# A change to a kernel

A Trainium2 kernel in raw Bass. Each change is traced through the code before it is run; then its result is given, and at the end why.

## The inputs

From the reference program:

~~~python
kernel_name = 'mk_gnn_preln_d4_gnn_r16_0a44e4'
~~~

The reference program's inputs, by name, type and shape:

~~~text
x: float32 [6250, 128]
src: int32 [200000]
dst: int32 [200000]
edge_type_8: int32 [200000]
edge_weight1: float32 [200000, 1]
L0_gnn_W: float32 [128, 256]
L0_gnn_b: float32 [128]
L1_gnn_W1: float32 [128, 128]
L1_gnn_b1: float32 [128]
L1_gnn_W2: float32 [128, 1]
L1_gnn_b2: float32 [1]
L1_gnn_W4: float32 [128, 128]
L1_gnn_b4: float32 [128]
L2_gnn_Wp: float32 [128, 128]
L2_gnn_bp: float32 [128]
L2_gnn_Wl: float32 [128, 128]
L2_gnn_bl: float32 [128]
L2_gnn_Wr: float32 [128, 128]
L3_gnn_weight: float32 [8, 128, 128]
L3_gnn_loop_weight: float32 [128, 128]
~~~

## The kernel

This version passes the check below. Parts that the changes do not touch are left out, as marked.

~~~python
import concourse.bass as bass
from concourse import mybir
from concourse.alu_op_type import AluOpType as ALU
from contextlib import ExitStack
import itertools
ACT = mybir.ActivationFunctionType
AXX = mybir.AxisListType.X
F32, I32, U32, BF16 = mybir.dt.float32, mybir.dt.int32, mybir.dt.uint32, mybir.dt.bfloat16
P = 128
TPG = 4
WIN = 64
CH = 4
NSLOT = 10
HP_SLOT = 7
HP_FIRST = 5
H3_SLOT = 5
NONE = 4
NONE_F = 3
PACK = 2
PACK_SHARE = 1168 / 1563
FIRST_SHARE = 880 / 1563
# ... lines 22 to 27 stand in the diff
MULTIPLY_STEP = 7
EARLY = 2
NQS = 3
NSR = 4
# ... lines 32 to 35 left out
        self.handle, self.value = handle, 0
    def up(self, by=1):
        self.value += by
        return self.value
def gnn_program(nc, ins, out):
    x_in = ins["x"]
    n_nodes, d = x_in.shape
    n_edges = ins["src"].shape[0]
    n_rel = ins["L3_gnn_weight"].shape[0]
    assert d == P
    nb = -(-n_nodes // P)
    npad = nb * P
    nt = -(-n_edges // P)
    ng = -(-nt // TPG)
    nr = -(-nt // P)
    npt = int(PACK_SHARE * nt + 1e-6) // TPG * TPG
    npg = npt // TPG
# ... lines 53 to 64 left out
    npg0 = npt0 // TPG
    bundle_of = {k: u for u, members in enumerate(bundles) for k in members}
    width_of = [bundle_w[bundle_of[k]] for k in range(npk)]
    place_of = [(k - bundles[bundle_of[k]][0]) * width_of[k] for k in range(npk)]
# ... lines 69 to 78 stand in the diff
    g_forms = [len(members) for members in g_bundles]
    chunks = [(c, min(CH, nb - c)) for c in range(0, nb, CH)]
    ready_at = [next((v for v, members in enumerate(g_bundles)
# ... lines 82 to 99 left out
    bundles3 = [list(range(k, min(len(packs3), k + per3))) for k in range(0, len(packs3), per3)]
    w3 = WIN3 * n_rel
# ... lines 102 to 104 left out
    with ExitStack() as ctx:
        def sb(name, shape, dt=F32):
            return ctx.enter_context(nc.sbuf_tensor(name, shape, dt))
        def sem(name):
            return Sem(ctx.enter_context(nc.semaphore(name)))
# ... lines 110 to 113 left out
        tab_pb = dram("tab_pb", (npad, P))
        tab_rel = dram("tab_rel", (npad * n_rel, P))
        dst_flat = dram("dst_flat", (nr * P * P,))
        parked = [dram("parked_rel", (P, nr * P), U32), dram("parked_wt", (P, nr * P))]
# ... lines 118 to 122 left out
        acc = sb("acc", [P, 2, npad])
# ... lines 124 to 126 left out
        spare = sb("rows", [P, HP_FIRST * hp_words])
        assert NSLOT * TPG * P <= HP_FIRST * hp_words
        rows = spare[:, 0:NSLOT * TPG * P].rearrange("p (a b c) -> p a b c", b=TPG, c=P)
        h3_words = TPG * H3 // 2
        rows_h3 = [spare[:, k * h3_words:(k + 1) * h3_words].bitcast(BF16).rearrange("p (t f) -> p t f", f=H3)
                   for k in range(H3_SLOT)]
# ... lines 133 to 139 stand in the diff
        win_node = sb("win_node", [P, ng])
        base_bint = sb("base_bint", [1, len(bundles) + len(g_bundles)], I32)
        col_node = sb("col_node", [P, len(bundles)])
        place = sb("place", [P, 2, P])
        third = sb("third", [P, nb * H3 // 2])
# ... lines 145 to 160 left out
        idx_rel = third[:, 0:rblk].bitcast(U32)
        wt = third[:, rblk:2 * rblk]
        wrel = third[:, 2 * rblk:2 * rblk + n_rel * P]
# ... lines 164 to 169 stand in the diff
        weights3 = acc[:, 1, :].rearrange("p (q c) -> p q c", c=SLOTS3 * n_rel)
        tmp_words = sb("tmp", [P, 4 * CH * P])
        tmp = tmp_words[:, :].rearrange("p (s b f) -> p s b f", s=4, f=P)
# ... lines 173 to 179 left out
        at = NSR * P // 2 + n_late
        iota_late = tmp_words[:, at:at + n_key // 2].bitcast(mybir.dt.int16)
        pairs_late = tmp_words[:, at + n_key // 2:at + 3 * (n_key // 2)].bitcast(BF16).rearrange("p (s k) -> p s k", s=2)
        idx_late = tmp_words[:, at + n_key // 2:at + n_key // 2 + n_late].bitcast(U32)
        assert at + 3 * (n_key // 2) <= 4 * CH * P
        turned_words = sb("turned_words", [P, max(2 * CH * P + nt3, NQS * n_key // 2)])
# ... lines 186 to 198 stand in the diff
        sum3 = wsum[:, 0:P]
        out3 = gsum[0:SLOTS3, 0:P]
        oneh = sb("oneh", [P, NONE_F, TPG, P])
# ... lines 202 to 217 left out
        ones = sb("ones", [P, P])
        iota_b = sb("iota_b", [P, P])
# ... lines 220 to 234 left out
        ps = [ctx.enter_context(nc.psum_tensor(f"ps{i}", [P, 512], F32)) for i in range(8)]
# ... lines 236 to 238 left out
        far3_banks = ps[5:8]
# ... lines 240 to 249 left out
        s_h = sem("s_h")
# ... lines 251 to 253 left out
        s_node = sem("s_node")
        s_relu = sem("s_relu")
        s_tab = [sem(f"s_tab{i}") for i in range(3)]
        s_tabh = sem("s_tabh")
        s_zero = sem("s_zero")
        s_row = [sem(f"s_row{i}") for i in range(max(NSLOT, HP_SLOT))]
        s_one = sem("s_one")
        s_onecol = sem("s_onecol")
        s_scat = sem("s_scat")
        s_add = sem("s_add")
# ... lines 264 to 283 left out
        s_key3 = sem("s_key3")
        s_key3T = sem("s_key3T")
# ... lines 286 to 291 left out
        s_sum3 = sem("s_sum3")
        s_rels3 = sem("s_rels3")
        s_out3 = sem("s_out3")
        s_place3 = sem("s_place3")
        s_put3 = sem("s_put3")
# ... lines 297 to 302 stand in the diff
        s_lo = sem("s_lo")
        s_park = sem("s_park")
        s_late = sem("s_late")
# ... lines 306 to 308 left out
        gen_sems = [{k: ctx.enter_context(nc.semaphore(f"g{layer}_{k}")) for k in
# ... lines 310 to 314 left out
        f_src, f_dst, f_rel = (scratch[:, i * rblk:(i + 1) * rblk] for i in range(4, 7))
# ... lines 316 to 319 left out
        tail = full_tiles - body
# ... lines 321 to 336 left out
        tiles = [min(TPG, nt - g * TPG) for g in range(ng)]
# ... lines 338 to 342 left out
        def rows_of(tab, c, m):
            return tab[c * P:(c + m) * P, :].rearrange("(b p) f -> p b f", p=P)
        plan = []
        bank_free, bank_held = {}, set()
        turn_at = {"bank": 0, "first": 0, "of": 6}
# ... lines 348 to 366 left out
        def node_up(count=1):
            return s_node.up(count)
        def x_up(c, count=1):
# ... lines 370 to 413 left out
        n_nmr = {}
# ... lines 415 to 421 left out
        def plan_pre(layer, i, c, m, early=False):
            if c not in n_nmr:
                yield from plan_stats(layer, i, c, m)
            h_at[c] = s_h.up()
            plan.append(("ln_h", dict(layer=layer, i=i, c=c, m=m, nmr=n_nmr[c], x=x_now.get(c, 0), tr=h_tr.get(c, 0),
# ... lines 427 to 433 stand in the diff
            plan_turn(c, m, slot)
            yield
            if layer == 1:
                k, free = take_bank()
# ... lines 438 to 441 left out
                plan.append(("p_out", dict(c=c, m=m, slot=slot, bank=k, mm=mm, stage=stage_free.get(slot, 0), relu=r,
                                           node=node_up())))
                give_bank(k, s_relu, r)
                stage_free[slot] = s_tab[slot].up(16 * 2)
            elif layer == 2:
                k, free = take_bank()
# ... lines 448 to 549 left out
        def plan_chunk(layer, i, c, m, added=0, gen=0, early=False):
# ... lines 551 to 553 left out
        def rounds(chains):
            chains, running = list(chains), []
            while chains or running:
                if chains:
                    running.append(chains.pop(0))
                running = [r for r in running if next(r, "end") != "end"]
                yield
# ... lines 561 to 563 left out
        def plan_edges_in():
# ... lines 565 to 567 left out
            for v in range(len(edge_maps)):
                for b0 in range(0, nr, CH):
                    k, free = take_bank()
# ... lines 571 to 583 left out
        win["total"] = s_prepT.up()
        win["all"] = s_prep.up()
# ... lines 586 to 599 stand in the diff
                    return
                sl = g % slots
                n_row[g] = s_row[sl].up(16 * tiles[g])
                plan.append(("gather", dict(layer=layer, g=g, slot=sl, free=slot_free.get(sl))))
# ... lines 604 to 607 left out
            n_group, n_gturn, n_gadd = {}, {}, {}
            tails, far_tails = [], {}
            def scatter(g):
                v = g_bundle_of[g]
                n_scat[g] = s_scat.up()
                slot_free[g % slots] = (s_scat, n_scat[g])
                first, last = g == g_bundles[v][0], g == g_bundles[v][-1]
                banks = 3 if layer == 3 else 2
                if first:
# ... lines 617 to 623 stand in the diff
            def finish_far(v, scat):
                st = dict(layer=layer, v=v, sums=sums, scat=scat, lo=s_glo.up(), free=n_gturn.get(v - 1, 0))
# ... lines 626 to 717 left out
            def plan_dense3():
# ... lines 719 to 721 left out
                def finish(u):
                    width = len(bundles3[u]) * w3
                    st = dict(u=u, width=width, slots=width // n_rel, cev=s_cev3.value, mult=s_mult3.up(), sum=s_sum3.up(),
                              rels=s_rels3.up(), out=s_out3.up(), place=s_place3.up(), put=s_put3.up(), sum_free=n_sum.get(u - 1, 0),
                              rels_free=n_rels.get(u - 1, 0), out_free=n_out.get(u - 1, 0), put_free=n_put.get(u - 1, 0),
                              put2=n_put.get(u - 2, 0), add_free=n_add.get(u - 1, 0))
                    n_mult[u], n_sum[u], n_rels[u], n_out[u], n_put[u] = (st[k] for k in ("mult", "sum", "rels", "out", "put"))
                    for q0 in range(0, nb, MULTIPLY_STEP):
                        plan.append(("mult3", dict(st, q0=q0, q1=min(nb, q0 + MULTIPLY_STEP))))
                        yield MULTIPLY_STEP * 400.0
                    for part in ("sum3", "rels3", "out3", "put3"):
                        plan.append((part, st))
                        yield 2000.0 if part == "rels3" else 0.0
                    plan.append(("add3", dict(u=u, put=n_put[u], add=s_add.value)))
                    n_add[u] = s_add.up()
                    yield 0.0
                for i in range(nt3 + NQ3 - 1):
# ... lines 739 to 745 stand in the diff
                        u, (t0, n) = k // per3, packs3[k]
                        n_cnt3[t] = s_count3.up()
                        plan.append(("count3", dict(i=t, pair=n_pair3[t], bank=2 * (k % 2), half=half, start=t == t0,
                                                    stop=t == t0 + n - 1, free=n_cev3.get(k - 2, 0) if t == t0 else 0)))
                        cost = 1700.0 + next(running, 0.0)
                        if t == t0 + n - 1:
                            n_cev3[k] = s_cev3.up()
                            plan.append(("evict3", dict(place=(k % per3) * w3, bank=2 * (k % 2), half=half, done=n_cnt3[t],
                                                        mult=n_mult.get(u - 1, 0) if k % per3 == 0 else 0)))
# ... lines 755 to 795 left out
            if layer == 0:
                for g in range(g0, min(g0 + 2, ng)):
# ... lines 798 to 803 stand in the diff
            if layer == 1:
                steps = ((1, expand), (4, scatter), (2, hidden), (2, gates), (0, gather), (0, fetch_window), (3, onehot),
# ... lines 806 to 818 left out
            by_pack = [(r, i, c, m) for (i, (c, m)), r in zip(enumerate(chunks), chunk_at) if layer == 2 and r is not None]
            running, first_bundle = [], g_bundle_of[g0]
# ... lines 821 to 827 stand in the diff
                for behind, step in steps:
                    if 0 <= turn - behind < ng - g0:
                        step(g0 + turn - behind)
                free = not dense3_left and next(self_steps, "end") == "end"
                for waiting, n_ready in ((by_group, first_bundle + len(n_gadd)), (by_pack, len(n_added))):
                    if free and waiting and len(running) < (0, 1, 2, 2)[layer] and n_ready >= waiting[0][0]:
                        _, i, c, m = waiting.pop(0)
# ... lines 835 to 871 left out
        def plan_general(layer, sums, g0):
            plan.append(("general", dict(layer=layer, sums=sums, g0=g0, add=s_add.value, gen=s_gen.up(),
                                         tab=[s.value for s in s_tab])))
        for layer in range(4):
            plan_edges(layer)
# ... lines 877 to 889 stand in the diff
                    chains += [plan_split(2, c, m, split_ready[c]) for c, m in chunks if c in taken]
                interleave(chains)
# ... lines 892 to 895 left out
        gen_one = rows[:, 3, :, :]
        gen_pd = rows[:, 5, :, :]
# ... lines 898 to 904 stand in the diff
            with e.Fori(lo, hi) as g:
                cols = bass.ds(g * TPG, TPG)
                rel, node = dst_rel[:, cols], win_node[:, bass.ds(g, 1)]
# ... lines 908 to 912 left out
                e.drain()
# ... lines 914 to 917 left out
                e.drain()
# ... lines 919 to 987 left out
        def sync_program(sp):
# ... lines 989 to 1008 left out
            for kind, st in plan:
# ... lines 1010 to 1032 left out
                                 ).then_inc(s_cld[u % 2].handle, 16)
                elif kind == "keys3":
# ... lines 1035 to 1040 stand in the diff
                    sp.dma_start(idx_rel, parked[0][:, :]).then_inc(s_late.handle, 16)
                    sp.dma_start(wt, parked[1][:, :]).then_inc(s_late.handle, 16)
                    sp.dma_start(wrel.rearrange("p (r o) -> p r o", r=n_rel),
                                 ins["L3_gnn_weight"].rearrange("r i o -> i r o")).then_inc(s_late.handle, 16)
                elif kind == "ln_h" and st["layer"] == 1:
# ... lines 1046 to 1051 stand in the diff
                    n = (H3, 0, 3 * P)[st["layer"]]
                    sp.dma_start(rows_of(tab_h3[st["layer"] // 2], c, m), h3[:, c:c + m, 0:n]).then_inc(s_tabh.handle, 16)
                elif kind == "p_out":
                    c, m, slot = st["c"], st["m"], st["slot"]
                    sp.wait_ge(s_relu.handle, st["relu"])
                    sp.dma_start(rows_of(tab_hp[:, 0:P], c, m), stage[:, slot, 0:m, :]).then_inc(s_tab[slot].handle, 16)
                    sp.wait_ge(s_node.handle, st["node"])
                    sp.dma_start(rows_of(tab_pb, c, m), stage2[:, slot, 0:m, :]).then_inc(s_tab[slot].handle, 16)
                elif kind == "rel":
                    b, sl = st["b"], st["sl"]
                    rel_rows = tab_rel.rearrange("(n r) f -> n (r f)", r=n_rel)
                    sp.wait_ge(s_relu.handle, st["relu"])
                    sp.wait_ge(s_node.handle, st["node"])
                    sp.dma_start(rel_rows[b * P:(b + 1) * P, :], stage_rel[:, sl, :]).then_inc(s_tab[sl].handle, 16)
                elif kind == "edges_begin" and st["layer"] == 2:
                    sp.wait_ge(s_tabh.handle, st["tabh"])
# ... lines 1068 to 1099 left out
        def gpsimd_program(pool):
# ... lines 1101 to 1112 left out
            for kind, st in plan:
                if kind == "windows":
                    pool.wait_ge(s_prep.handle, st["start"])
                elif kind == "edges_begin":
                    pool.wait_ge(s_tabh.handle, st["tabh"])
                    for k in range(3):
                        if st["tab"][k]:
                            pool.wait_ge(s_tab[k].handle, st["tab"][k])
                    if st["layer"] == 2:
                        pool.wait_ge(s_lo.handle, st["lo"])
                    elif st["layer"] == 3:
                        pool.wait_ge(s_late.handle, s_late.value)
                elif kind == "gather":
                    g = st["g"]
                    table, idx = tables[st["layer"]]
                    sl = st["slot"]
                    to = (rows_h3, rows_hp, rows_h3, rows_at)[st["layer"]][sl]
                    n = table.shape[1]
                    if st["free"]:
                        pool.wait_ge(st["free"][0].handle, st["free"][1])
                    for t in range(tiles[g]):
# ... lines 1134 to 1139 stand in the diff
                    pool.iota(iota_late, [[1, n_key]], base=0, channel_multiplier=0).then_inc(s_iota_late.handle, 1)
                elif kind == "late":
# ... lines 1142 to 1144 left out
                elif kind == "clear":
                    pool.wait_ge(s_prep.handle, st["all"])
                    pool.memset(acc[:, :, :], 0.0).then_inc(s_zero.handle, 1)
                elif kind == "post_mm" and st["layer"] == 0:
# ... lines 1149 to 1152 left out
                    pool.memset(acc[:, 0:2, c * P:(c + m) * P], 0.0).then_inc(s_zero.handle, 1)
                elif kind == "general":
                    flag = outside_flag(pool, st["layer"])
# ... lines 1156 to 1159 left out
        def scalar_program(act):
# ... lines 1161 to 1166 left out
            for kind, st in plan:
# ... lines 1168 to 1278 left out
                elif kind == "sum3":
                    act.wait_ge(s_mult3.handle, st["mult"])
                    if st["rels_free"]:
                        act.wait_ge(s_rels3.handle, st["rels_free"])
                    act.copy(sum3[:, 0:st["width"]], ps[4][:, 0:st["width"]]).then_inc(s_sum3.handle, 1)
                elif kind == "out3":
# ... lines 1285 to 1287 left out
                    act.copy(out3[0:st["slots"], :], ps[4][0:st["slots"], P:2 * P]).then_inc(s_out3.handle, 1)
                elif kind == "far_out":
                    n_part = P + 1 if st["sums"] == 2 else P
                    act.wait_ge(s_scat.handle, st["scat"])
                    if st["free"]:
# ... lines 1293 to 1298 stand in the diff
                    act.wait_ge(s_hid.handle, st["hid"])
                    if st["gate"]:
# ... lines 1301 to 1306 left out
                    if st["one"]:
                        act.wait_ge(s_one.handle, st["one"])
                    act.activation(gate[:, sl, 0:m], zed[:, sl, 0:m], ACT.Sigmoid, bias=b2[:, 0:1]
                                   ).then_inc(s_gate.handle, 1)
                elif kind == "general" and st["layer"] == 1:
                    flag = outside_flag(act, st["layer"])
                    with act.If(flag):
                        general_scalar(act, st["layer"])
        def vector_program(dve):
# ... lines 1316 to 1324 left out
            for kind, st in plan:
# ... lines 1326 to 1389 left out
                    dve.tensor_copy(stage_rel[:, sl, half:2 * half], node_banks[st["bank"][1]][:, 0:half]
                                    ).then_inc(s_node.handle, 1)
# ... lines 1392 to 1395 left out
                    dve.tensor_copy(to[:, c:c + m], node_banks[st["bank"]][:, 0:m]).then_inc(s_node.handle, 1)
# ... lines 1397 to 1460 left out
                elif kind == "onehot":
                    g = st["g"]
                    m = tiles[g]
                    if st["scat"]:
                        dve.wait_ge(s_scat.handle, st["scat"])
                    if st["layer"] == 1:
                        dve.wait_ge(s_gate.handle, st["gate"])
                    if st["layer"] in (1, 3):
                        for t in range(m):
                            col = g * TPG + t
# ... lines 1471 to 1473 left out
                        last.then_inc(s_one.handle, 1)
                    else:
                        cols = slice(g * TPG, g * TPG + m)
# ... lines 1477 to 1482 stand in the diff
                    i, slot = st["i"], st["i"] % NQ3
                    if st["count"]:
# ... lines 1485 to 1490 stand in the diff
                elif kind == "put3":
                    if st["put2"]:
                        dve.wait_ge(s_put3.handle, st["put2"])
                    n = st["slots"]
                    dve.tensor_scalar(place[0:n, st["u"] % 2, 0:WIN], iota_b[0:n, 0:WIN], col_node3[0:n, st["u"]:st["u"] + 1], None,
                                      ALU.is_equal).then_inc(s_place3.handle, 1)
                elif kind == "add3":
                    u = st["u"]
                    dve.wait_ge(s_put3.handle, st["put"])
                    dve.wait_ge(s_add.handle, st["add"])
                    start = dve.value_load(base3_int[0:1, u:u + 1], min_val=0, max_val=npad - WIN)
                    a = acc[:, 0, bass.ds(start, WIN)]
                    dve.tensor_tensor(out=a, in0=a, in1=ps[4][:, 2 * P:2 * P + WIN], op=ALU.add).then_inc(s_add.handle, 1)
# ... lines 1504 to 1577 left out
                    dve.tensor_tensor(out=v, in0=v, in1=rows_hp[st["slot"]][:, 0:m, 0:P], op=ALU.subtract
                                      ).then_inc(s_diff.handle, 1)
# ... lines 1580 to 1604 left out
        def vector_windows(dve, st):
# ... lines 1606 to 1692 left out
            dve.tensor_tensor(out=key[:, :], in0=key[:, :], in1=f_in, op=ALU.mult).then_inc(s_prep.handle, 1)
            dve.tensor_scalar(gi, gd, 0.0, None, ALU.is_ge).then_inc(s_prep.handle, 1)
            dve.wait_ge(s_prep.handle, n + 4)
            dve.tensor_scalar(key[:, :], key[:, :], 1.0, None, ALU.subtract).then_inc(s_prep.handle, 1)
# ... lines 1697 to 1703 left out
            dve.wait_ge(s_prepT.handle, st["total"])
            dve.tensor_scalar(outside[:, :], ps_t[0][0:1, 0:1], -1.0, float(n_edges + npt * P), ALU.mult, ALU.add
                              ).then_inc(s_prep.handle, 1)
            dve.wait_ge(s_prep.handle, st["all"])
# ... lines 1708 to 1713 stand in the diff
            first_row, first_col = rows3()
            n_packs = len(packs3)
            at = 8 * nt3
# ... lines 1717 to 1722 left out
            dve.drain()
# ... lines 1724 to 1729 left out
            dve.drain()
            for u, members in enumerate(bundles3):
                dve.tensor_scalar(base[:, u:u + 1], pack_abs[:, members[0]:members[0] + 1], float(npad - WIN), None, ALU.min)
            dve.drain()
            for u, members in enumerate(bundles3):
                a, b = members[0], members[-1] + 1
                nodes = first_col[:, u * SLOTS3:u * SLOTS3 + (b - a) * WIN3].rearrange("p (k w) -> p k w", w=WIN3)
                for w in range(WIN3):
# ... lines 1738 to 1743 stand in the diff
            k = t = 0
            for n, end in PACKS3:
# ... lines 1746 to 1749 left out
            dve.drain().then_inc(s_key3.handle, 1)
# ... lines 1751 to 1754 left out
            dve.drain()
# ... lines 1756 to 1758 left out
            dve.wait_ge(s_key3T.handle, st["spread"])
# ... lines 1760 to 1763 left out
            dve.drain()
            dve.tensor_scalar(f_in, f_key, 0.0, None, ALU.is_ge)
            dve.drain()
            dve.scalar_tensor_tensor(out=f_in, in0=f_key, scalar=float(WIN3), in1=f_in, op0=ALU.is_lt, op1=ALU.mult)
            dve.scalar_tensor_tensor(out=f_rel, in0=f_key, scalar=float(n_rel), in1=f_rel, op0=ALU.mult, op1=ALU.add)
            dve.drain()
            dve.scalar_tensor_tensor(out=f_rel, in0=f_blk, scalar=float(w3), in1=f_rel, op0=ALU.mult, op1=ALU.add)
            dve.tensor_reduce(out=n_inside3[:, :], in_=f_in, axis=AXX, op=ALU.add)
            dve.drain()
# ... lines 1773 to 1783 stand in the diff
            v = node_banks[st["bank"]][:, 0:m * P].rearrange("p (b f) -> p b f", f=P)
            dve.wait_ge(s_mm.handle, st["mm"])
            if layer == 0:
                dve.wait_ge(s_h.handle, st["read"])
                dve.tensor_tensor(out=xc, in0=v, in1=xc, op=ALU.add).then_inc(s_node.handle, 1)
                dve.wait_ge(s_node.handle, st["first"])
                dve.tensor_tensor(out=xc, in0=xc, in1=bcast(bias0, m), op=ALU.add).then_inc(s_node.handle, 1)
            elif layer == 1:
# ... lines 1792 to 1795 left out
                dve.wait_ge(s_node.handle, st["first"])
                dve.wait_ge(s_h.handle, st["read"])
# ... lines 1798 to 1845 left out
        def tensor_program(pe):
# ... lines 1847 to 1855 left out
            for kind, st in plan:
# ... lines 1857 to 1916 left out
                elif kind == "post_mm":
# ... lines 1918 to 1920 left out
                    if st["free"]:
                        pe.wait_ge(st["free"][0].handle, st["free"][1])
                    for j in range(m):
                        col = acc[:, 0, (c + j) * P:(c + j + 1) * P]
# ... lines 1925 to 1930 left out
                elif kind == "edges_begin":
                    pe.wait_ge(s_node.handle, st["node"])
# ... lines 1933 to 1935 left out
                        pe.wait_ge(s_lo.handle, st["lo"])
                elif kind == "keys3":
# ... lines 1938 to 1949 stand in the diff
                    pe.wait_ge(s_pair3.handle, st["pair"])
                    if st["free"]:
                        pe.wait_ge(s_cev3.handle, st["free"])
# ... lines 1953 to 1956 left out
                elif kind == "mult3":
                    q0, q1, width = st["q0"], st["q1"], st["width"]
                    if q0 == 0:
                        pe.wait_ge(s_cev3.handle, st["cev"])
                        if st["sum_free"]:
                            pe.wait_ge(s_sum3.handle, st["sum_free"])
                    for q in range(q0, q1):
                        last = pe.matmul(ps[4][:, 0:width], h[:, q, :], weights3[:, q, 0:width], start=q == 0, stop=q == nb - 1)
                    if q1 == nb:
                        last.then_inc(s_mult3.handle, 1)
                elif kind == "rels3":
# ... lines 1968 to 1970 left out
                    by_rel = sum3[:, 0:st["width"]].rearrange("p (c r) -> p c r", r=n_rel)
# ... lines 1972 to 1975 left out
                elif kind == "put3":
                    n = st["slots"]
                    pe.wait_ge(s_place3.handle, st["place"])
                    pe.wait_ge(s_out3.handle, st["out"])
                    if st["add_free"]:
# ... lines 1981 to 1986 stand in the diff
                    pe.wait_ge(s_row[slot].handle, st["row"])
                    if st["first"] and st["add"]:
                        pe.wait_ge(s_add.handle, st["add"])
# ... lines 1990 to 2001 left out
                    last.then_inc(s_scat.handle, 1)
# ... lines 2003 to 2065 left out
                        general_tensor(pe, st["layer"], st["sums"])
# ... lines 2067 to 2091 left out
~~~

## The check

Each version is built for the chip and then run in the instruction-level simulator with its race detector on. The run must end, and the outputs must be finite and agree with the reference within bounds. A version can fail by a data race, a semaphore race, a deadlock, NaN or inf, wrong values, a read of memory that it has not written, or a refusal by the build. The simulator fills memory that was never written with NaN and refuses most reads of bytes that still belong to an earlier tile.

## Change 1, to the kernel above

~~~diff
--- before.py
+++ after.py
@@ -22,6 +22,7 @@
 BUNDLE = 128
 PACKS3 = ((4, 36), (2, 76), (1, 148))
 WIN3, SLOTS3, NQ3 = 2, 16, 3
+HEAD_END, HEAD_WIN, HEAD_SPAN, HEAD_BATCH = 66, 16, 11, 4
 SPAN = 108
 MARGIN = 64
 H3 = 3 * 128 + 4
@@ -69,10 +70,18 @@
     wmax = max(bundle_w)
     nt3 = PACKS3[-1][1]
     ng3 = nt3 // TPG
+    heads = []
+    while not heads or heads[-1][-1] < HEAD_END - 1:
+        a = heads[-1][-1] + 1 if heads else ng3
+        n = max([m for m in range(1, HEAD_END - a + 1) if n_nodes * (2 * a + m) * m * TPG * TPG <= HEAD_SPAN * nt * nt] + [1])
+        heads.append(list(range(a, a + n)))
+    head_of = {g: e for e, members in enumerate(heads) for g in members}
+    head_batches = [list(range(e, min(len(heads), e + HEAD_BATCH))) for e in range(0, len(heads), HEAD_BATCH)]
+    nth = HEAD_END * TPG
     g_bundles = []
     while not g_bundles or g_bundles[-1][-1] < ng - 1:
         a = g_bundles[-1][-1] + 1 if g_bundles else 0
-        end = min(e for e in (ng3, npg0, npg, ng) if e > a)
+        end = min(e for e in (HEAD_END, npg0, npg, ng) if e > a)
         n = max(1, max([m for m in range(1, end - a + 1) if 2 * n_nodes * (a + m) * m * TPG * TPG <= SPAN * nt * nt] + [1]))
         g_bundles.append(list(range(a, a + n)))
     g_bundle_of = {g: v for v, members in enumerate(g_bundles) for g in members}
@@ -133,7 +142,6 @@
         rows_at = [rows[:, k, :, :] for k in range(NSLOT)]
         stage = spare[:, 0:2 * CH * P].rearrange("p (s b f) -> p s b f", s=2, f=P)
         stage2 = spare[:, 2 * CH * P:4 * CH * P].rearrange("p (s b f) -> p s b f", s=2, f=P)
-        stage_rel = spare[:, 0:3 * n_rel * P].rearrange("p (s f) -> p s f", s=3)
         rest2 = spare[:, 4 * CH * P:6 * CH * P].rearrange("p (s b f) -> p s b f", s=2, f=P)
         idx_src = sb("idx_src", [P, rblk], U32)
         dst_rel = sb("dst_rel", [P, rblk])
@@ -164,6 +172,8 @@
         at3 = 2 * rblk + n_rel * P
         iota3 = third[:, at3:at3 + nb * w3]
         pairs3 = third[:, at3 + nb * w3:at3 + (1 + NQ3) * nb * w3].rearrange("p (s k) -> p s k", s=NQ3)
+        stage_rel = third[:, at3 + nb * w3:at3 + nb * w3 + 3 * n_rel * P].rearrange("p (s f) -> p s f", s=3)
+        assert at3 + nb * w3 + 3 * n_rel * P <= nb * H3 // 2
         at3 += (1 + NQ3) * nb * w3
         srow3 = third[:, at3:at3 + NQ3 * P].rearrange("p (s r) -> p s r", s=NQ3)
         assert at3 + NQ3 * P <= nb * H3 // 2
@@ -186,13 +196,15 @@
         hT = turned_words[:, 0:2 * CH * P].rearrange("p (s e) -> p s e", s=2)
         hid = hT
         pairs = turned_words[:, 0:NQS * n_key // 2].bitcast(BF16).rearrange("p (s k) -> p s k", s=NQS)
-        key3 = sb("key3", [P, nt3])
+        base_head = sb("base_head", [1, len(heads)], I32)
+        sums_head = tmp_words[:, 0:2 * HEAD_BATCH * P].rearrange("p (s w) -> p s w", s=2)
         src_row3 = turned_words[:, 2 * CH * P:2 * CH * P + nt3]
         col_node3 = sb("col_node3", [SLOTS3, len(bundles3)])
         base3_int = sb("base3_int", [1, len(bundles3)], I32)
         n_inside3 = sb("n_inside3", [P, 1])
         outside3 = sb("outside3", [1, 1], I32)
         key = sb("key", [P, npt])
+        key3 = key[:, 0:nth]
         rest0 = key[:, 0:2 * CH * P].rearrange("p (s b f) -> p s b f", s=2, f=P)
         wsum = sb("wsum", [BUNDLE, P + 2])
         gsum = sb("gsum", [P, P + 2])
@@ -297,6 +309,9 @@
         s_glo = sem("s_glo")
         s_gev = sem("s_gev")
         s_gturn = sem("s_gturn")
+        s_hsum = sem("s_hsum")
+        s_hrel = sem("s_hrel")
+        s_idxh = sem("s_idxh")
         s_clean = sem("s_clean")
         s_part = sem("s_part")
         s_sub = sem("s_sub")
@@ -427,7 +442,7 @@
                                       read=h_read.get(c, 0), pack=h_pack["n"], store=list(h_kept), h=h_at[c])))
             x_read[c] = h_at[c]
             del n_nmr[c]
-            if layer == 1:
+            if layer in (1, 3):
                 s_tabh.up(16)
             yield
             slot = EARLY if early else next(turn_slots) % 2
@@ -586,14 +601,67 @@
         plan.append(("windows", win))
         slot_free = {slot: (s_park, s_park.value) for slot in range(H3_SLOT)}
         taken = set()
+        n_scat_head = {}
+        def plan_heads(rel):
+            slot_free.clear()
+            n_copy, n_put, tails = {}, {}, []
+            plan.append(("heads_begin", dict(tabh=s_tabh.value, node=s_node.value)))
+            def scatter(g, one, row):
+                e = head_of[g]
+                first, last = g == heads[e][0], g == heads[e][-1]
+                n_scat_head[g] = s_scat.up()
+                slot_free[g % NSLOT] = (s_scat, n_scat_head[g])
+                plan.append(("scatter_h", dict(g=g, slot=g % NSLOT, bank=e % 3, first=first, last=last, one=one, row=row,
+                                               copy=n_copy.get(e - 3, 0), put=n_put.get(e - 3, 0))))
+                if last:
+                    k, at = e // HEAD_BATCH, e % HEAD_BATCH
+                    n_copy[e] = s_hsum.up()
+                    plan.append(("sum_h", dict(bank=e % 3, half=k % 2, at=at, scat=n_scat_head[g],
+                                               rel=n_rel_h.get(k - 2, 0) if at == 0 else 0)))
+                    if e == head_batches[k][-1]:
+                        tails.append(finish(k))
+            n_rel_h = {}
+            def finish(k):
+                members = head_batches[k]
+                n_rel_h[k] = s_hrel.up()
+                bank = members[-1] % 3
+                plan.append(("rels_h", dict(half=k % 2, n=len(members), bank=bank, copy=n_copy[members[-1]])))
+                yield
+                for j, e in enumerate(members):
+                    plan.append(("add_h", dict(e=e, j=j, bank=bank, rel=n_rel_h[k], add=s_add.value)))
+                    s_add.up()
+                n_put[members[-1]] = s_add.value
+            n_row, n_one = {}, {}
+            for g in range(ng3, HEAD_END + 1):
+                if g < HEAD_END:
+                    n_row[g] = s_row[g % NSLOT].up(16 * tiles[g])
+                    plan.append(("gather_h", dict(g=g, slot=g % NSLOT, free=slot_free.get(g % NSLOT))))
+                    n_one[g] = s_one.up()
+                    plan.append(("onehot_h", dict(g=g, scat=n_scat_head.get(g - NONE_F, 0))))
+                next(rel, None)
+                if g % 3:
+                    next(rel, None)
+                for tail in [t for t in tails]:
+                    if next(tail, "end") == "end":
+                        tails.remove(tail)
+                if g > ng3:
+                    scatter(g - 1, n_one[g - 1], n_row[g - 1])
+            for tail in tails:
+                for _ in tail:
+                    pass
+            for _ in rel:
+                pass
         def plan_edges(layer):
             taken.clear()
             slots = (H3_SLOT, HP_SLOT, H3_SLOT, NSLOT)[layer]
-            if layer:
+            if layer in (1, 2):
                 slot_free.clear()
-            g0 = (npg0, 0, npg, ng3)[layer]
+            g0 = (npg0, 0, npg, HEAD_END)[layer]
             sums = 2 if layer < 2 else 1
             n_row, n_one, n_scat = {}, {}, {}
+            if layer == 3:
+                n_scat.update(n_scat_head)
+                added_before = s_add.value
             n_bc, n_pw, n_oneT, n_expand, n_hid, n_z, n_gate = ({} for _ in range(7))
             def gather(g):
                 if g in n_row:
@@ -617,7 +685,7 @@
                     for _ in far_tails.pop(v - banks, ()):
                         pass
                 plan.append(("scatter", dict(layer=layer, g=g, v=v, slot=g % slots, sums=sums, one=n_one[g], row=n_row[g],
-                                             first=first, last=last, add=n_gadd.get(v - banks, 0))))
+                                             first=first, last=last, add=n_gadd.get(v - banks, added_before if layer == 3 else 0))))
                 if last:
                     far_tails[v] = (finish3 if layer == 3 else finish_far)(v, n_scat[g])
                     tails.append(far_tails[v])
@@ -739,7 +807,8 @@
                     cost = 0.0
                     if i < nt3:
                         n_pair3[i] = s_pair3.up()
-                        plan.append(("pair3", dict(i=i, count=n_cnt3.get(i - NQ3, 0), pair=n_pair3[i])))
+                        plan.append(("pair3", dict(i=i, count=n_cnt3.get(i - NQ3, 0), pair=n_pair3[i],
+                                                   tab=[s.value for s in s_tab])))
                     t = i - NQ3 + 1
                     if t >= 0:
                         k = pack3_of[t]
@@ -798,6 +867,9 @@
                     gather(g)
                 plan.append(("clear", dict(all=win["all"])))
                 s_zero.up()
+            if layer == 3:
+                for g in range(g0, g0 + 3):
+                    gather(g)
             plan.append(("cleared", dict(zero=s_zero.value)))
             if layer:
                 plan_general(layer, sums, g0)
@@ -821,7 +893,7 @@
             self_steps = plan_late_self() if layer == 3 else iter(())
             per_turn, credit = pack_cost / (ng - g0) / (0.8 if layer == 3 else 0.9 if layer == 1 else 1.0), 0.0
             if layer == 2:
-                plan.append(("keys3", dict(rows=s_key3.up(), spread=s_key3T.up(), total=s_key3T.up())))
+                plan.append(("keys3", dict(rows=s_key3.up(), spread=s_key3T.up(), total=s_key3T.up(), heads=s_key3.up(4))))
             dense3_left = layer == 3
             for turn in range(turns):
                 tails[:] = [tail for tail in tails if next(tail, "end") != "end"]
@@ -877,13 +949,29 @@
             if layer == 2:
                 left = [(i, c, m) for i, (c, m) in enumerate(chunks) if c not in taken]
                 updates = rounds([plan_post(2, i, c, m, s_add.value, s_gen.value) for i, c, m in left])
-                def when_updated(i, c, m):
-                    while c not in n_nmr:
-                        next(updates)
-                    yield from plan_pre(3, i, c, m)
                 ahead = [(i, c, m) for i, (c, m) in enumerate(chunks) if c in taken]
-                for _ in rounds([when_updated(*chunk) for chunk in ahead + left]):
+                chains = [plan_pre(3, i, c, m) for i, c, m in ahead + left]
+                waiting, n_h = [c for _, c, _ in ahead + left], 0
+                def relations():
+                    for k in range(len(chains) + 1):
+                        if k < len(chains):
+                            next(chains[k])
+                            yield k
+                        if k:
+                            for _ in chains[k - 1]:
+                                yield k
+                            yield k
+                turn_at["first"], turn_at["of"] = 0, 3
+                rel, at = relations(), 0
+                while n_h < len(chains):
                     next(updates, None)
+                    if waiting[n_h] in n_nmr:
+                        next(chains[n_h])
+                        n_h += 1
+                    if at < n_h - 1:
+                        at = next(rel)
+                plan_heads(rel)
+                turn_at["first"], turn_at["of"] = 0, 6
             else:
                 chains = [plan_chunk(layer, i, c, m, s_add.value, s_gen.value) for i, (c, m) in enumerate(chunks) if c not in taken]
                 if layer == 1:
@@ -898,7 +986,7 @@
         gen_bank = ps[6]
         def outside_flag(eng, layer):
             flag = outside3 if layer == 3 else outside
-            return eng.value_load(flag[0:1, 0:1], min_val=0, max_val=n_edges + (npt + nt3) * P)
+            return eng.value_load(flag[0:1, 0:1], min_val=0, max_val=n_edges + (npt + nth) * P)
         def general_vector(e, layer, sums, lo, hi, in_packs):
             q = gen_sems[layer]
             idx = tables[layer][1]
@@ -1035,6 +1123,7 @@
                     sp.wait_ge(s_park.handle, s_park.value)
                     sp.wait_ge(s_count.handle, s_count.value)
                     sp.dma_start(tmp_words[:, 0:nt3].bitcast(U32), parked[0][:, 0:nt3]).then_inc(s_idx3.handle, 16)
+                    sp.dma_start(idx_head, parked[0][:, nt3:nth]).then_inc(s_idxh.handle, 16)
                 elif kind == "late":
                     sp.wait_ge(s_pack.handle, st["pack"])
                     sp.wait_ge(s_park.handle, s_park.value)
@@ -1046,6 +1135,10 @@
                     c, m = st["c"], st["m"]
                     sp.wait_ge(s_h.handle, st["h"])
                     sp.dma_start(rows_of(tab_hp[:, P:2 * P], c, m), h[:, c:c + m, :]).then_inc(s_tabh.handle, 16)
+                elif kind == "ln_h" and st["layer"] == 3:
+                    c, m = st["c"], st["m"]
+                    sp.wait_ge(s_h.handle, st["h"])
+                    sp.dma_start(rows_of(tab_pb, c, m), h[:, c:c + m, :]).then_inc(s_tabh.handle, 16)
                 elif kind == "split_lo":
                     c, m = st["c"], st["m"]
                     sp.wait_ge(s_lo.handle, st["lo"])
@@ -1134,6 +1227,17 @@
                         col = g * TPG + t
                         pool.indirect_dma_start(out=to[:, t, 0:n], out_offset=None, in_=table[:, :],
                                                 in_offset=bass.IndirectOffsetOnAxis(ap=idx[:, col:col + 1], axis=0)
+                                                ).then_inc(s_row[sl].handle, 16)
+                elif kind == "heads_begin":
+                    pool.wait_ge(s_tabh.handle, st["tabh"])
+                elif kind == "gather_h":
+                    g, sl = st["g"], st["slot"]
+                    if st["free"]:
+                        pool.wait_ge(st["free"][0].handle, st["free"][1])
+                    for t in range(tiles[g]):
+                        col = g * TPG + t
+                        pool.indirect_dma_start(out=rows_at[sl][:, t, :], out_offset=None, in_=tab_pb[:, :],
+                                                in_offset=bass.IndirectOffsetOnAxis(ap=idx_src[:, col:col + 1], axis=0)
                                                 ).then_inc(s_row[sl].handle, 16)
                 elif kind == "iota_late":
                     pool.wait_ge(s_node.handle, st["node"])
@@ -1293,6 +1397,14 @@
                         act.wait_ge(s_gturn.handle, st["free"])
                     at = 0 if st["layer"] == 1 else 2 * P
                     act.copy(gsum[:, 0:n_part], far_banks[st["v"] % 2][:, at:at + n_part]).then_inc(s_glo.handle, 1)
+                elif kind == "heads_begin":
+                    act.wait_ge(s_node.handle, st["node"])
+                elif kind == "sum_h":
+                    at = st["at"] * P
+                    act.wait_ge(s_scat.handle, st["scat"])
+                    if st["rel"]:
+                        act.wait_ge(s_hrel.handle, st["rel"])
+                    act.copy(sums_head[:, st["half"], at:at + P], far3_banks[st["bank"]][:, 0:P]).then_inc(s_hsum.handle, 1)
                 elif kind == "gates":
                     g = st["g"]
                     m, sl = tiles[g], g % 2
@@ -1477,6 +1589,25 @@
                         dve.tensor_tensor(out=onehb[:, g % NONE, 0:m, :], in0=iota_b[:, :].unsqueeze(1).to_broadcast([P, m, P]),
                                           in1=dst_rel[:, cols].unsqueeze(2).to_broadcast([P, m, P]), op=ALU.is_equal
                                           ).then_inc(s_one.handle, 1)
+                elif kind == "heads_begin":
+                    dve.wait_ge(s_late.handle, s_late.value)
+                elif kind == "onehot_h":
+                    g = st["g"]
+                    if st["scat"]:
+                        dve.wait_ge(s_scat.handle, st["scat"])
+                    for t in range(tiles[g]):
+                        col = g * TPG + t
+                        last = dve.tensor_scalar(oneh[:, g % NONE_F, t, :], iota_b[:, :], key3[:, col:col + 1], wt[:, col:col + 1],
+                                                 ALU.is_equal, ALU.mult)
+                    last.then_inc(s_one.handle, 1)
+                elif kind == "add_h":
+                    e, at = st["e"], P + st["j"] * HEAD_WIN
+                    dve.wait_ge(s_hrel.handle, st["rel"])
+                    dve.wait_ge(s_add.handle, st["add"])
+                    start = dve.value_load(base_head[0:1, e:e + 1], min_val=0, max_val=npad - HEAD_WIN)
+                    a = acc[:, 0, bass.ds(start, HEAD_WIN)]
+                    dve.tensor_tensor(out=a, in0=a, in1=far3_banks[st["bank"]][:, at:at + HEAD_WIN], op=ALU.add
+                                      ).then_inc(s_add.handle, 1)
                 elif kind == "keys3":
                     vector_keys3(dve, st)
                 elif kind == "pair3":
@@ -1485,6 +1616,8 @@
                         dve.wait_ge(s_count3.handle, st["count"])
                     if i == 0:
                         dve.wait_ge(s_iota3.handle, 1)
+                        for k in range(3):
+                            dve.wait_ge(s_tab[k].handle, st["tab"][k])
                     dve.tensor_scalar(srow3[:, slot, :], iota_b[:, :], src_row3[:, i:i + 1], None, ALU.is_equal)
                     dve.tensor_scalar(pairs3[:, slot, :], iota3, key3[:, i:i + 1], wt[:, i:i + 1], ALU.is_equal, ALU.mult
                                       ).then_inc(s_pair3.handle, 1)
@@ -1708,6 +1841,11 @@
         def rows3():
             at = 9 * nt3
             return tmp_words[0:1, at:at + nt3], tmp_words[0:1, at + nt3:at + nt3 + len(bundles3) * SLOTS3]
+        def heads_row():
+            at = 10 * nt3 + len(bundles3) * SLOTS3 + nth - nt3
+            return tmp_words[0:1, at:at + HEAD_END - ng3], tmp_words[0:1, at + HEAD_END - ng3:at + HEAD_END - ng3 + nth - nt3]
+        idx_head = tmp_words[:, 10 * nt3 + len(bundles3) * SLOTS3:10 * nt3 + len(bundles3) * SLOTS3 + nth - nt3].bitcast(U32)
+        assert 10 * nt3 + len(bundles3) * SLOTS3 + 2 * (nth - nt3) + HEAD_END - ng3 <= 4 * CH * P
         def vector_keys3(dve, st):
             idx, u_rel, u_blk, u_row = (tmp_words[:, k * nt3:(k + 1) * nt3].bitcast(U32) for k in range(4))
             f_rel, f_blk, f_key, f_in = (tmp_words[:, k * nt3:(k + 1) * nt3] for k in range(4, 8))
@@ -1738,6 +1876,21 @@
                     dve.tensor_scalar(nodes[:, :, w], pack_abs[:, a:b], base[:, u:u + 1], float(w), ALU.subtract, ALU.add)
                 dve.tensor_scalar(pack_far[:, a:b], pack_abs[:, a:b], base[:, u:u + 1], float(WIN - WIN3), ALU.subtract, ALU.is_gt)
             dve.tensor_copy(base3_int[:, :], base)
+            head_abs, head_row = heads_row()
+            head_base = tmp_words[0:1, 7 * nt3 + len(bundles3):7 * nt3 + len(bundles3) + len(heads)]
+            dve.tensor_tensor(out=head_abs, in0=dst_rel[0:1, nt3:nth].rearrange("p (g t) -> p g t", t=TPG)[:, :, 0],
+                              in1=win_node[0:1, ng3:HEAD_END], op=ALU.add)
+            dve.drain()
+            for e, members in enumerate(heads):
+                k = members[0] - ng3
+                dve.tensor_scalar(head_base[:, e:e + 1], head_abs[:, k:k + 1], float(npad - HEAD_WIN), None, ALU.min)
+            dve.drain()
+            dve.tensor_copy(base_head[:, :], head_base)
+            for e, members in enumerate(heads):
+                for g in members:
+                    k = g - ng3
+                    dve.tensor_scalar(head_row[:, k * TPG:(k + 1) * TPG], head_base[:, e:e + 1].to_broadcast([1, TPG]),
+                                      win_node[0:1, g:g + 1], None, ALU.subtract)
             dve.drain()
             dve.scalar_tensor_tensor(out=pack_off, in0=pack_far, scalar=4.0 * npad, in1=pack_off, op0=ALU.mult, op1=ALU.add)
             dve.drain()
@@ -1773,11 +1926,31 @@
             dve.scalar_tensor_tensor(out=f_rel, in0=f_rel, scalar=1.0, in1=f_in, op0=ALU.add, op1=ALU.mult)
             dve.tensor_tensor(out=n_inside3[:, :], in0=n_inside3[:, :], in1=n_inside[:, :], op=ALU.add)
             dve.drain()
-            dve.tensor_scalar(key3[:, :], f_rel, 1.0, None, ALU.subtract).then_inc(s_key3.handle, 1)
+            dve.tensor_scalar(key3[:, 0:nt3], f_rel, 1.0, None, ALU.subtract).then_inc(s_key3.handle, 1)
+            head_rel = idx_head.bitcast(F32)
+            head_key, head_in = (tmp_words[:, k * nt3:k * nt3 + nth - nt3] for k in (4, 6))
+            n_in_head = tmp_words[:, 5 * nt3:5 * nt3 + 1]
+            dve.wait_ge(s_idxh.handle, 16)
+            dve.tensor_scalar(idx_head, idx_head, n_rel - 1, None, ALU.bitwise_and)
+            dve.drain()
+            dve.tensor_copy(head_rel, idx_head)
+            dve.tensor_tensor(out=head_key, in0=dst_rel[:, nt3:nth], in1=ps[2][:, nt3:nth], op=ALU.subtract)
+            dve.drain()
+            dve.tensor_scalar(head_in, head_key, 0.0, None, ALU.is_ge)
+            dve.drain()
+            dve.scalar_tensor_tensor(out=head_in, in0=head_key, scalar=float(HEAD_WIN), in1=head_in, op0=ALU.is_lt, op1=ALU.mult)
+            dve.scalar_tensor_tensor(out=head_key, in0=head_key, scalar=float(n_rel), in1=head_rel, op0=ALU.mult, op1=ALU.add)
+            dve.drain()
+            dve.tensor_reduce(out=n_in_head, in_=head_in, axis=AXX, op=ALU.add)
+            dve.scalar_tensor_tensor(out=head_key, in0=head_key, scalar=1.0, in1=head_in, op0=ALU.add, op1=ALU.mult)
+            dve.drain()
+            dve.tensor_tensor(out=n_inside3[:, :], in0=n_inside3[:, :], in1=n_in_head, op=ALU.add)
+            dve.tensor_scalar(key3[:, nt3:nth], head_key, 1.0, None, ALU.subtract).then_inc(s_key3.handle, 1)
+            dve.drain().then_inc(s_key3.handle, 1)
             dve.wait_ge(s_key3T.handle, st["total"])
-            dve.tensor_scalar(outside3[:, :], ps[3][0:1, 64:65], -1.0, float(n_edges + (npt + nt3) * P), ALU.mult, ALU.add
+            dve.tensor_scalar(outside3[:, :], ps[3][0:1, 64:65], -1.0, float(n_edges + (npt + nth) * P), ALU.mult, ALU.add
                               ).then_inc(s_key3.handle, 1)
-            dve.wait_ge(s_key3.handle, st["rows"] + 2)
+            dve.wait_ge(s_key3.handle, st["rows"] + 4)
         def vector_self_add(dve, st):
             layer, i, c, m = st["layer"], st["i"], st["c"], st["m"]
             xc = x[:, c:c + m, :]
@@ -1938,12 +2111,13 @@
                     first_row, first_col = rows3()
                     pe.wait_ge(s_key3.handle, st["rows"])
                     pe.matmul(ps[2][:, 0:nt3], ones[0:1, :], first_row, start=True, stop=True)
+                    pe.matmul(ps[2][:, nt3:nth], ones[0:1, :], heads_row()[1], start=True, stop=True)
                     for u, members in enumerate(bundles3):
                         n = len(members) * WIN3
                         last = pe.matmul(ps[3][0:n, u:u + 1], first_col[:, u * SLOTS3:u * SLOTS3 + n], ones[0:1, 0:1],
                                          start=True, stop=True)
                     last.then_inc(s_key3T.handle, 1)
-                    pe.wait_ge(s_key3.handle, st["rows"] + 1)
+                    pe.wait_ge(s_key3.handle, st["rows"] + 3)
                     pe.matmul(ps[3][:, 64:65], ones[:, :], n_inside3[:, :], start=True, stop=True).then_inc(s_key3T.handle, 1)
                 elif kind == "count3":
                     slot = st["i"] % NQ3
@@ -1981,6 +2155,26 @@
                         pe.wait_ge(s_add.handle, st["add_free"])
                     pe.matmul(ps[4][:, 2 * P:2 * P + WIN], out3[0:n, :], place[0:n, st["u"] % 2, 0:WIN], start=True, stop=True
                               ).then_inc(s_put3.handle, 1)
+                elif kind == "scatter_h":
+                    g, m, slot = st["g"], tiles[st["g"]], st["slot"]
+                    pe.wait_ge(s_one.handle, st["one"])
+                    pe.wait_ge(s_row[slot].handle, st["row"])
+                    if st["first"]:
+                        if st["copy"]:
+                            pe.wait_ge(s_hsum.handle, st["copy"])
+                        if st["put"]:
+                            pe.wait_ge(s_add.handle, st["put"])
+                    for t in range(m):
+                        last = pe.matmul(far3_banks[st["bank"]][:, 0:P], rows[:, slot, t, :], oneh[:, g % NONE_F, t, :],
+                                         start=st["first"] and t == 0, stop=st["last"] and t == m - 1)
+                    last.then_inc(s_scat.handle, 1)
+                elif kind == "rels_h":
+                    pe.wait_ge(s_hsum.handle, st["copy"])
+                    by_rel = sums_head[:, st["half"], 0:st["n"] * P].rearrange("p (c r) -> p c r", r=n_rel)
+                    for r in range(n_rel):
+                        last = pe.matmul(far3_banks[st["bank"]][:, P:P + st["n"] * HEAD_WIN], wrel[:, r * P:(r + 1) * P], by_rel[:, :, r],
+                                         start=r == 0, stop=r == n_rel - 1)
+                    last.then_inc(s_hrel.handle, 1)
                 elif kind == "scatter":
                     g, v, m, slot = st["g"], st["v"], tiles[st["g"]], st["slot"]
                     pe.wait_ge(s_one.handle, st["one"])
~~~

### Trace

1. Inventory, in diff order.
- Constants HEAD_END=66, HEAD_WIN=16, HEAD_SPAN=11, HEAD_BATCH=4; `heads`, `nth` = 264; the bundle boundary moves from ng3 to 66.
- `stage_rel` moves from `spare` to `third`. `key3` becomes `key[:, 0:nth]`. `base_head` and `sums_head` (`tmp_words` 0:1024) are new.
- Semaphores s_hsum, s_hrel, s_idxh are new. Layer 3 `ln_h` also counts s_tabh.
- `plan_heads` is new; layer 3 starts at group 66 and inherits slots, scatter counts and `added_before`.
- `pair3` waits on s_tab; `keys3` has four extra s_key3 counts; the pre-layer-3 order is rewritten with three turning banks.
- SP loads `idx_head` and stores h to `tab_pb`. Pool, ACT, DVE and PE get the head instructions.

2. Sizes. PACKS3 ends at 148, so nt3=148, ng3=37, and heads cover groups 37..65. `weights3` is indexed by q<nb, and its inner width is 16*n_rel, so n_rel=8. A head has 16*8=128 keys, exactly P. Four heads fill 512 words of one half of `sums_head`; two halves use 1024 of 2048. The rels output spans columns 128..191 of a 512-word bank. All legal.

3. Does the `tmp_words` layout in `keys3` collide? With 65 packs in bundles of 8 there are 9 bundles, if per3 is 16/2. `idx_head` starts at 1480+144=1624 and ends at 1740; `head_abs` is 1740..1769; `head_row` is 1769..1885, below 2048. `head_key` takes 592..708 over `f_rel`, after the drain that follows the `key3` write. `head_in` takes 888..1004 over the dead `f_key`; `n_in_head` is word 740, in the dead `f_blk`. `head_base` follows nine words into slot 7, which `f_in` overwrites only later. The left-out lines place `base` and the pack arrays, so that one neighbour cannot be checked.

4. DVE dependencies in `keys3`. `head_abs`, drain, `head_base`, drain, then `base_head` and `head_row`, drain before the s_key3 increment for rows. The later block drains between the mask, the cast, the compare, the fused product and the reduce. The last sum into `n_inside3` comes after a drain and precedes `dve.drain().then_inc`. Closed.

5. Semaphore count there. Rows=1, the old key3 write makes 2, the head write 3, the drain 4, outside 5. PE waits rows+3=4; DVE ends on rows+4=5; the plan raises 1+4=5. They agree. PE thus reads `n_inside3` after its last writer.

6. Is `key` dead when `key3` is written into it? SP issues the index load only after `s_count.value`, the final count, and DVE consumes s_idx3 before this code. The pair builds that read `key` run earlier on DVE. Layer 2's general path is planned before `keys3`. Closed.

7. Arithmetic. `head_row` = base - win_node, so `dst_rel - ps[2]` = absolute node - base. In range, key = node*8+rel; out of range, (key+1)*0-1 = -1 and matches nothing. The outside count becomes n_edges+(npt+264)*128, matching what is added. `scatter_h` forms [feature, key]; `rels_h` multiplies `wrel[:, r*P:]` by the stride-8 columns of relation r, giving [output feature, node], the form `add3` puts into `acc[:, 0]`.

8. One-hot slots. At g=37..39 no scatter wait; at g=40 the wait is n_scat_head[37], planned in turn 38. At g=65 it is head 62. Layer 3's g=66 can find 63 by `n_scat.update`. Rows slots are g%10: g=47 waits slot 7's scatter of 37; layer 3 keeps the map. PE's row count is stored per group. Closed.

9. Bank reuse. Could a new head overwrite an unread relation output? A batch's last head e scatters in turn T; `rels_h` is planned in T+1, its adds in T+2. Even with one group per head, e+3 begins in T+3, where n_put[e] exists and `pe.wait_ge(s_add...)` is issued. The copy of e itself precedes `rels_h` by s_hsum. Batch k+2 reuses a half after n_rel_h[k]. Layer 3 takes the banks with `added_before`. All three close.

10. First use of ps[5:8]: `scatter_h` has no bank wait at e=0..2. It waits s_one, whose DVE producer follows all layer 2 adds on the same strict FIFO, and those adds wait for ACT's copies. `wt` is covered by `dve.wait_ge(s_late...)`; `wrel` reaches PE by s_one, s_scat, s_hsum.

11. Table. SP stores h after s_h; Pool waits the total of s_tabh before any head gather, and every layer 3 `ln_h` is planned by then because the loop runs until n_h equals the chunk count. The last h also follows layer 2's reads of `spare`, so uncleared slots are safe. `stage_rel` no longer lies in `spare`.

12. `stage_rel` overlaps `pairs3`. DVE waits all three s_tab values at i==0 before its first write there, and those count the finished stores. It lies past `iota3` and the late loads. Closed.

13. Is `acc` zero when `add_h` runs, since "cleared" comes later? Pool's clears planned at `post_mm` are for layer 0 only; the head gathers lead to s_row, s_scat, s_hsum, s_hrel. The lines that clear after layer 2 are left out, so this link cannot be checked here.

14. Deadlock at `heads_begin`: DVE needs SP's late loads. Their plan entry is left out; it carries layer 2's pack count, which fits a place before the heads. `relations` advances chain k only after its first step: at=0 needs n_h=2, at=1 needs n_h=3. No cycle is visible.

15. Weighing. No printed line yields a certain fault. The riskiest new access is `add_h` on `acc`, with some doubt over unseen clearing lines. The forecast is a pass.

Verdict before the run: it passes the check (chance of passing: 66 in 100).

### Result

The version failed with a data race.

~~~text
PsumBankConflict: PSUM bank conflict (core 0): PE WRITE(ps4) and the earlier DVE READ(ps4) both use PSUM bank 4, partitions 0-31, and nothing orders them: the earlier instruction is DVE instruction #8817 and engine PE is only synchronized with DVE instructions through #8816.
Prior Instruction I-43687 : DVE TensorTensor out=[dt.float32@acc_set:R[DVE_tmp_43690][[12544, 128], [1, 64]]] in=[dt.float32@acc_set:R[DVE_tmp_43690][[12544, 128], [1, 64]], dt.float32@ps4_set+256:[[512, 128], [1, 64]]] op=AluOpType.add  update:S[s_add]++1
Current Instruction I-64725 :  PE Matmult wait:S[s_sum3]>=12 out=[dt.float32@ps4_set:[[512, 128], [1, 80]]] in=[dt.float32@acc_set+6272:[[12544, 128], [1, 80]], dt.float32@h_set:[[6272, 128], [1, 128]]] start_tensor_calc=True stop_tensor_calc=False tile_size=(128, 128) tile_position=(0, 0) 
~~~

## Trying a fix

The PE write is the first `mult3` of a bundle: it waits `s_sum3` >= 12 and fills `ps[4][:, 0:80]`. The DVE read is the `add3` operand `ps[4][:, 2 * P:2 * P + WIN]`, likely the bundle before. Disjoint columns still share bank 4. `s_sum3` covers only ACT's copy; `add_free` is waited on in `put3`, after `mult3`. Once no `pair3` follows that add, only a layer 3 scatter's `s_one` could order PE behind it. The new `g0` of HEAD_END shortens `ng - g0` and raises `per_turn`, so likely no scatter now falls between. A repair that keeps both in bank 4 must order every bundle's first `mult3` after the preceding add. `add_free` already carries that count; waiting at `q0 == 0` serves all bundles, whatever the pacing. The printed head banks have their `s_add` waits.

~~~diff
--- before.py
+++ after.py
@@ -2133,4 +2133,6 @@
                     if q0 == 0:
                         pe.wait_ge(s_cev3.handle, st["cev"])
+                        if st["add_free"]:
+                            pe.wait_ge(s_add.handle, st["add_free"])
                         if st["sum_free"]:
                             pe.wait_ge(s_sum3.handle, st["sum_free"])
~~~

The wait puts PE's write to bank 4 behind the DVE add. `add_free` counts an `add3` already planned, whose own waits concern earlier work, so no cycle appears; no increment or space changes. The count is nonzero only if the bundles' finishes run one after another, which the left-out driver likely does. The race may have hidden another lost ordering. A pass is more likely than not. Chance of passing: 72 in 100.

The patched version passed the check.

The pass confirms that the missing order on bank 4 was the fault and bears out that `add_free` is nonzero where it matters; the patched version was not run on a chip. The cure keeps all of the change and gives up `mult3` overlapping the previous `add3`. "only a layer 3 scatter's `s_one`" is too narrow: `scatter` also waits `s_add`. The lost scatter and the order of the finishes were guesses at left-out lines.

## Why change 1 failed

The rule, from the simulator's message and the Trainium skill's PSUM page, is that two engines in one bank and quadrant need ordering even at disjoint columns. The unpatched lines stand in the passing kernel too; there, likely, a later DVE increment that PE awaited happened to order them. An overlap on a chip raises `PSUM_COLLISION` and can corrupt the read.

The trace in hindsight. No step visited `ps[4]`. Of the PSUM banks, steps 9 and 10 checked only the far ones, and step 15 said "No printed line yields a certain fault", which left the ordering of the unchanged dense code untested when the groups around it moved.

The printed `mult3`, `put3` and `add3` show the gap. The last bundle has 5 one-tile packs, while `finish` yields 12 times (seven `mult3` parts for nb=49, four parts, then the add). The final `pair3`, planned `NQ3 - 1` turns ahead of its `count3`, need not come after the add of u=11. The suspicion was open to a reader; the exact schedule was not.

Step 3 is also wrong: `PACKS3` gives 9+20+72=101 packs, so "65 packs" and 9 bundles should be 101 and 13. `idx_head` is then 1688..1804, `head_abs` 1804..1833, `head_row` 1833..1949, and `head_base` starts 13 words into slot 7. The total still fits in 2048.

To carry over. When a change moves groups out of a loop that is interleaved with another PE chain, recheck each unchanged start of a shared PSUM bank for an order, by its own wait or through others, behind every other engine's last access to the same bank and quadrant, not only to the same columns.
